# A change to a kernel

A Trainium2 kernel in raw Bass. Each change is traced through the code before it is run; then its result is given, and at the end why.

## The inputs

From the reference program:

~~~python
kernel_name = 'mk_conv_seq_d2_conv_nhwc64_3f072b'
~~~

The reference program's inputs, by name, type and shape:

~~~text
x: float32 [2, 256, 64, 64]
L0_conv_w_theta: float32 [128, 256]
L0_conv_b_theta: float32 [128]
L0_conv_w_phi: float32 [128, 256]
L0_conv_b_phi: float32 [128]
L0_conv_w_g: float32 [128, 256]
L0_conv_b_g: float32 [128]
L0_conv_w_out: float32 [256, 128]
L0_conv_b_out: float32 [256]
L1_conv_norm1_g: float32 [256]
L1_conv_norm1_b: float32 [256]
L1_conv_qkv_w: float32 [768, 256]
L1_conv_qkv_b: float32 [768]
L1_conv_rpb_table: float32 [225, 8]
L1_conv_proj_w: float32 [256, 256]
L1_conv_proj_b: float32 [256]
L1_conv_gaze_w: float32 [9, 9, 1, 256]
L1_conv_gaze_b: float32 [256]
L1_conv_norm2_g: float32 [256]
L1_conv_norm2_b: float32 [256]
L1_conv_fc1_w: float32 [1024, 256]
L1_conv_fc1_b: float32 [1024]
L1_conv_fc2_w: float32 [256, 1024]
L1_conv_fc2_b: float32 [256]
~~~

## The kernel

This version passes the check below. Parts that the changes do not touch are left out, as marked.

~~~python
from contextlib import ExitStack
import concourse.bass as bass
from concourse import mybir
F32 = mybir.dt.float32
BF16 = mybir.dt.bfloat16
ALU = mybir.AluOpType
ACT = mybir.ActivationFunctionType
X = mybir.AxisListType.X
P = 128
B, C, H, W = 2, 256, 64, 64
PIX = H * W
CH = C // 2
KT = C // P
LK = CH * H
HALF = W
CHUNK = 512
ROWS = CHUNK // W
CHUNKS = PIX // CHUNK
GROUP = 512
QT = GROUP // P
GROUPS = LK // GROUP
UNITS = LK // (2 * P)
MAXCH = QT * LK // 512
KCH = LK // 512
TURNS = UNITS // 4 - 1
VX = 2 * W + 1
# ... lines 27 to 33 left out
PADW = W + GK - 1
# ... lines 35 to 40 left out
VEC = {}
_n = 0
for _name, _w in (("b_g", 1), ("b_out", KT), ("norm1_g", KT), ("norm1_b", KT), ("qkv_b", 3 * KT), ("proj_b", KT),
                  ("gaze_b", KT), ("norm2_g", KT), ("norm2_b", KT), ("fc1_b", FT), ("fc2_b", KT)):
    VEC[_name] = _n
    _n += _w
NVEC = _n
def nonlocal_part(nc, x, wqk, bqk, wg, wout, vec, ident, x1):
    with ExitStack() as ctx:
# ... lines 50 to 56 left out
        wout_sb = sb("wout_sb", [P, C])
        vec_sb = sb("vec_sb1", [P, NVEC])
        ident_sb = sb("ident_sb1", [P, P])
        x_ring = sb("x_ring", [P, 2, KT, ROWS, 2, W])
        proj = sb("proj", [P, 2, 2, 2 * CH])
        q1 = sb("q1", [P, LK], BF16)
        q2 = sb("q2", [P, LK], BF16)
# ... lines 64 to 66 left out
        probs = sb("probs", [P, 2, 2 * GROUP])
        p_high = sb("p_high", [P, 4, 2 * GROUP], BF16)
        p_low = sb("p_low", [P, 4, 2 * GROUP], BF16)
        chunk_max = sb("chunk_max", [P, KCH, QT])
        qmax = sb("qmax", [P, QT])
        neg_max = sb("neg_max", [P, QT])
        rden = sb("rden", [P, QT])
        o_high = sb("o_high", [P, QT * W])
        o_low = sb("o_low", [P, QT * W])
        o_grp = sb("o_grp", [P, QT * W])
        x_res = sb("x_res", [P, KT, QT * W])
        y = sb("y", [P, KT, QT * W])
        sT = ctx.enter_context(nc.psum_tensor("sT", [P, 2, 2, 512], F32))
        s_max = ctx.enter_context(nc.psum_tensor("s_max", [P, 2, 512], F32))
        acc = ctx.enter_context(nc.psum_tensor("acc", [P, 2, 512], F32))
        shift_ps, out_ps = s_max[:, 0], s_max[:, 1]
        weights_landed = sem("weights_landed")
        x_landed = [sem("x_landed0"), sem("x_landed1")]
        qk_projected = sem("qk_projected")
        qk_biased = sem("qk_biased")
        high_done = sem("high_done")
        split_done = sem("split_done")
        g_projected = sem("g_projected")
        g_high = sem("g_high")
        g_ready = sem("g_ready")
        kl_zeroed = sem("kl_zeroed")
        max_scored = sem("max_scored")
        max_free = sem("max_free")
        qmax_done = sem("qmax_done")
        neg_ready = sem("neg_ready")
        row_done = sem("row_done")
        row_high = sem("row_high")
        shift_ready = sem("shift_ready")
        scored = sem("scored")
        probs_ready = sem("probs_ready")
        high_ready = sem("high_ready")
        low_ready = sem("low_ready")
        low_ready2 = sem("low_ready2")
        pv_done = sem("pv_done")
        rden_done = sem("rden_done")
        normed = sem("normed")
        out_projected = sem("out_projected")
        res_landed = sem("res_landed")
        y_ready = sem("y_ready")
        y_stored = sem("y_stored")
        LOADS = 6
        block = ctx.enter_context(nc.Block())
        @block.sync
        def _(sp):
            for dst, src in ((wqk_sb[:], wqk.rearrange("(k p) o -> p k o", p=P)), (bqk_sb[:], bqk),
# ... lines 117 to 130 stand in the diff
                        :, :, bass.ts(g, QT * W)]).then_inc(res_landed, 16)
                    sp.wait_ge(y_ready, b * GROUPS + g + 2)
                    sp.dma_start(x1[b].rearrange("(k p) n -> p k n", p=P)[:, :, bass.ts(g, QT * W)],
                                 y[:]).then_inc(y_stored, 16)
            sp.wait_ge(y_stored, 16 * (B * GROUPS + 1))
        @block.tensor
        def _(pe):
            def score_max(n, t, kc, buf):
                pe.wait_ge(max_free, n + 1)
                nc.tensor.matmul(s_max[:, buf], q1[:, bass.ts(t, P)], kh[:, bass.ts(kc, 512)], start=True,
                                 stop=True).then_inc(max_scored, 1)
            def score_t(unit, g, u, buf, free):
                if free:
                    pe.wait_ge(high_ready, unit - 1)
                qs = bass.ts(g, GROUP)
                for k in range(2):
                    ks = bass.ts(2 * u + k, P)
                    nc.tensor.matmul(sT[:, buf, k], kh[:, ks], q1[:, qs], start=True, stop=False)
                    last = nc.tensor.matmul(sT[:, buf, k], kl[:, ks], q2[:, qs], start=False, stop=True)
                last.then_inc(scored, 1)
            def weigh(unit, u, buf, first=False):
                for k, low in enumerate((low_ready, low_ready2)):
                    pe.wait_ge(low, unit + 1)
                    for t in range(QT):
                        out = acc[:, t // 2, (t % 2) * VX:(t % 2 + 1) * VX]
                        cols = slice(k * GROUP + t * P, k * GROUP + (t + 1) * P)
                        nc.tensor.matmul(out, p_high[:, buf, cols], g_sb[:, 2 * u + k, :],
                                         start=first and k == 0 and t % 2 == 0, stop=False, skip_group_check=True)
                        last = nc.tensor.matmul(out[:, 0:W + 1], p_low[:, buf, cols], g_sb[:, 2 * u + k, 0:W + 1],
                                                start=False, stop=False, skip_group_check=True)
                last.then_inc(pv_done, 1)
            def shift_rows(grp):
                pe.wait_ge(neg_ready, grp + 2)
                for t in range(QT):
# ... lines 165 to 187 stand in the diff
                        score_t(u0 + u + 1, g, u + 1, (j + 1) % 2, True)
                        if ahead:
                            for c in (2 * j, 2 * j + 1):
                                score_max(n0 + 8 * i + 8 + c, (g + 1) * QT + c % QT, 2 * i + 2 + c // QT, c % 2)
                        weigh(u0 + u - 1, u - 1, (j + 1) % 4)
                score_t(u0 + UNITS - 1, g, UNITS - 1, 1, True)
                weigh(u0 + UNITS - 3, UNITS - 3, 1)
                if ahead:
# ... lines 196 to 206 stand in the diff
                    for k in range(2):
                        chunk = b * CHUNKS + 2 * i + k
                        pe.wait_ge(x_landed[k], 64 * (b * (CHUNKS // 2) + i) + 64)
                        for hh in range(ROWS // 2):
                            if hh >= 2:
                                pe.wait_ge(qk_biased, chunk * 4 + hh)
                            else:
                                pe.wait_ge(qk_biased, chunk * 4 + 1)
                            for j in range(2):
                                row = 2 * hh + j
                                for kt in range(KT):
                                    xs = x_ring[:, k, kt, row].rearrange("p c w -> p (c w)")
                                    last = nc.tensor.matmul(sT[:, hh % 2, 0, j * 2 * CH:(j + 1) * 2 * CH], xs,
                                                            wqk_sb[:, kt], start=kt == 0, stop=kt == KT - 1)
                            last.then_inc(qk_projected, 1)
                        pe.wait_ge(g_ready, chunk + 1)
                        for kt in range(KT):
                            last = nc.tensor.matmul(s_max[:, 0], wg_sb[:, kt], x_ring[:, k, kt, :, 0], start=kt == 0,
                                                    stop=kt == KT - 1)
                        last.then_inc(g_projected, 1)
                with pe.Fori(0, MAXCH // 8) as i:
                    pe.wait_ge(split_done, (b + 1) * CHUNKS * 4 + 1)
                    pe.wait_ge(g_ready, (b + 1) * CHUNKS + 1)
                    pe.wait_ge(y_ready, b * GROUPS + 1)
# ... lines 231 to 239 stand in the diff
            def exponent(unit, buf, reused, reused_high):
                act.wait_ge(scored, unit + 1)
                if reused:
                    act.wait_ge(low_ready, unit - 1)
                    act.wait_ge(low_ready2, unit - 1)
                src = sT[:, buf % 2].rearrange("p k n -> p (k n)")
                nc.scalar.activation(probs[:, buf % 2], src, ACT.Exp).then_inc(probs_ready, 1)
                if reused_high:
                    act.wait_ge(pv_done, unit - 3)
                nc.scalar.activation(p_high[:, buf], src, ACT.Exp).then_inc(high_ready, 1)
            with act.Fori(0, B) as b:
                with act.Fori(0, CHUNKS) as c:
                    chunk = b * CHUNKS + c
                    for hh in range(ROWS // 2):
                        act.wait_ge(qk_biased, chunk * 4 + hh + 2)
                        pr = proj[:, hh % 2]
                        cols = bass.ds(c * ROWS * CH + hh * 2 * CH, 2 * CH)
                        def two(t, lo=0, hi=P):
                            return t[lo:hi, cols].rearrange("p (r o) -> p r o", r=2)
# ... lines 259 to 265 stand in the diff
                    u0 = (b * GROUPS + g) * UNITS
                    for u in range(4):
                        exponent(u0 + u, u, u >= 2, False)
                    with act.Fori(0, TURNS) as i:
                        for k in range(4):
# ... lines 271 to 277 stand in the diff
                for buf in range(4):
                    pool.wait_ge(high_ready, 4 * i + buf + 1)
                    nc.gpsimd.tensor_tensor(p_low[:, buf, GROUP:], probs[:, buf % 2, GROUP:], p_high[:, buf, GROUP:],
                                            ALU.subtract).then_inc(low_ready2, 1)
        @block.vector
        def _(dve):
            def maximum(n0, c, buf):
                dve.wait_ge(max_scored, n0 + c + 1)
                nc.vector.tensor_reduce(chunk_max_flat[:, bass.ds(c, 1)], s_max[:, buf], X,
                                        ALU.max).then_inc(max_free, 1)
            def low_probs(unit, buf):
                dve.wait_ge(high_ready, unit + 1)
                nc.vector.tensor_tensor(p_low[:, buf, 0:GROUP], probs[:, buf % 2, 0:GROUP], p_high[:, buf, 0:GROUP],
                                        ALU.subtract).then_inc(low_ready, 1)
            def negate(grp):
                dve.wait_ge(max_free, 2 + (grp + 1) * MAXCH)
                dve.wait_ge(neg_ready, grp + 1)
# ... lines 295 to 316 stand in the diff
                    for j in range(4):
                        low_probs(u0 + 4 * i + 1 + j, (j + 1) % 4)
                        for c in (2 * j, 2 * j + 1):
                            look(8 * i + 8 + c, c % 2)
                low_probs(u0 + UNITS - 3, 1)
                if ahead:
# ... lines 323 to 330 stand in the diff
                    return a.rearrange("p (b t w) -> p b t w", b=2, t=2)
                for bank in range(2):
                    last = nc.vector.reciprocal(rden[:, 2 * bank:2 * bank + 2].unsqueeze(2), outs[:, bank, :, W:W + 1])
                last.then_inc(rden_done, 1)
                dve.wait_ge(rden_done, 3 * grp + 1)
                scale = tiles(rden[:]).to_broadcast([P, 2, 2, W])
                nc.vector.tensor_tensor(tiles(o_low[:]), outs[:, :, :, W + 1:VX], scale, ALU.mult).then_inc(rden_done, 1)
# ... lines 338 to 351 stand in the diff
            nc.vector.memset(chunk_max[:, 1], 0.0).then_inc(max_free, 1)
            nc.vector.memset(g_sb[:, :, W:W + 1], 1.0)
            nc.vector.memset(kl[HALF:P, :].bitcast(F32), 0.0).then_inc(kl_zeroed, 1)
            dve.wait_ge(kl_zeroed, 1)
            nc.vector.memset(kl[HALF:HALF + 1, :], 1.0)
            nc.vector.memset(kl[HALF + 32:HALF + 33, :], 1.0)
            with dve.Fori(0, B) as b:
                nc.vector.memset(q2[HALF:P, :].bitcast(F32), 0.0)
                with dve.Fori(0, CHUNKS) as c:
                    chunk = b * CHUNKS + c
                    def bias(hh):
                        dve.wait_ge(split_done, chunk * 4 + (hh if hh >= 2 else 1))
                        dve.wait_ge(qk_projected, chunk * 4 + hh + 1)
                        nc.vector.tensor_tensor(proj[:, hh % 2], sT[:, hh % 2, 0].rearrange("p (r o) -> p r o", r=2),
                                                bqk_sb[:].unsqueeze(1).to_broadcast([P, 2, 2 * CH]),
                                                ALU.add).then_inc(qk_biased, 1)
                    def low(hh):
                        dve.wait_ge(high_done, chunk * 4 + hh + 1)
                        cols = bass.ds(c * ROWS * CH + hh * 2 * CH, 2 * CH)
                        pr = proj[:, hh % 2]
                        ql = q1[HALF:P, cols].rearrange("p (r o) -> p r o", r=2)
                        nc.vector.tensor_tensor(ql, pr[HALF:P, :, 0:CH], ql, ALU.subtract)
                        nc.vector.tensor_tensor(kl[0:HALF, cols].rearrange("p (r o) -> p r o", r=2),
                                                pr[0:HALF, :, CH:2 * CH],
                                                kh[0:HALF, cols].rearrange("p (r o) -> p r o", r=2),
                                                ALU.subtract).then_inc(split_done, 1)
                    bias(0)
                    bias(1)
                    low(0)
                    bias(2)
                    low(1)
                    bias(3)
                    low(2)
                    low(3)
                    dve.wait_ge(g_high, chunk + 1)
                    rows = g_sb[:, bass.ts(c, ROWS)]
                    nc.vector.scalar_tensor_tensor(rows[:, :, W + 1:VX], s_max[:, 0].rearrange("p (r w) -> p r w", w=W),
                                                   vec_sb[:, VEC["b_g"]:VEC["b_g"] + 1], rows[:, :, 0:W],
                                                   ALU.add, ALU.subtract).then_inc(g_ready, 1)
                with dve.Fori(0, MAXCH // 2) as i:
# ... lines 392 to 401 stand in the diff
            return ctx.enter_context(nc.sbuf_tensor("window_" + name, shape, dt))
        def sem(name):
            return ctx.enter_context(nc.semaphore("window_" + name))
        PAIRS = CHUNK // P
        qkvw_sb = sb("qkvw_sb", [P, KT, 3 * C])
        bv_sb = sb("bv_sb", [P, C])
        rpb_sb = sb("rpb_sb", [P, HP * WS * WS])
        vec_sb = sb("vec_sb2", [P, NVEC])
        ident_sb = sb("ident_sb2", [P, P])
        mean_w = sb("mean_w", [P, P])
        eps = sb("eps", [P, 1])
        x_in = sb("x_in", [P, 2, KT, CHUNK])
        xc = sb("xc", [P, KT, CHUNK])
        sq = sb("sq", [P, KT, CHUNK])
        std = sb("std", [P, CHUNK])
        rstd = sb("rstd", [P, CHUNK])
        xh = sb("xh", [P, KT, CHUNK])
        xn = sb("xn", [P, KT, CHUNK])
        qm = sb("qm", [P, KT, 2, W // WS, 2, WS * WS])
        qb4 = sb("qb4", [P, KT])
        k_sb = sb("k_sb", [P, KT, CHUNK])
        vt = sb("vt", [P, 2, 4, C])
        att = sb("att", [P, PAIRS, CHUNK])
        amax = sb("amax", [P, PAIRS, NH])
        den = sb("den", [P, PAIRS, NH])
        rden = sb("rden2", [P, PAIRS, NH])
        attT = sb("attT", [P, 2, CHUNK])
        o_sb = sb("o_sb", [P, 2, KT, CHUNK])
        def bank(name):
            return ctx.enter_context(nc.psum_tensor("window_" + name, [P, 512], F32))
        pj = [bank("pj0"), bank("pj1")]
        sc = [bank("sc0"), bank("sc1")]
        tp = [bank("tp0"), bank("tp1")]
        ob = [bank("ob0"), bank("ob1")]
        weights_landed = sem("weights_landed2")
        setup_done = sem("setup_done")
        x_landed = [sem("xin_landed0"), sem("xin_landed1")]
        mean_done = sem("mean_done")
        centered = sem("centered")
# ... lines 441 to 467 left out
        TILES = B * CHUNKS
        def v(name, kt=0):
            return vec_sb[:, VEC[name] + kt:VEC[name] + kt + 1]
        def win(t):
            return t.rearrange("p (c r s) -> p r c s", c=W // WS, r=WS)
# ... lines 473 to 478 left out
        def _(sp):
            for dst, src in ((vec_sb[:], vec), (qkvw_sb[:], qkvw.rearrange("(k p) o -> p k o", p=P)), (bv_sb[:], bv),
                             (rpb_sb[:], rpb), (ident_sb[:], ident)):
                sp.dma_start(dst, src).then_inc(weights_landed, 16)
            def load(b, i, k):
                sp.dma_start(x_in[:, k], x1[b].rearrange("(k p) n -> p k n", p=P)[
                    :, :, bass.ts(i, CHUNK)]).then_inc(x_landed[k], 16)
            def pair(b, i, following):
                for k in range(2):
                    n = b * CHUNKS + 2 * i + k
                    if following:
                        sp.wait_ge(centered, n + 2)
                        load(following[0], 2 * following[1] + k, k)
                    sp.wait_ge(vt_ready, n * 2 + 4)
                    rows = v_img[b].rearrange("q (r i) (s c) n -> i c r s q n", i=WS, c=WS)[bass.ds(2 * i + k, 1)]
                    for c in range(W // WS):
                        half = slice(64 * (c % 2), 64 * (c % 2) + 64)
                        for q in range(4):
                            sp.dma_start(rows[0, c, :, :, q], vt[half, k, c // 2, 64 * q:64 * q + 64]).then_inc(
                                v_stored[k], 16)
            load(0, 0, 0)
            load(0, 1, 1)
            for b in range(B):
                with sp.Fori(0, CHUNKS // 2 - 1) as i:
                    pair(b, i, (b, i + 1))
                pair(b, CHUNKS // 2 - 1, (b + 1, 0) if b + 1 < B else None)
            for k in range(2):
                sp.wait_ge(v_stored[k], 16 * 32 * (TILES // 2) + 1)
                sp.wait_ge(o_stored[k], 16 * (TILES // 2) + 1)
        @block.gpsimd
        def _(pool):
            for s, free in ((centered, 1), (scaled, 1), (xn_ready, 1), (vt_ready, 2), (o_copied, 1), (att_biased, 2),
                            (transposed, PAIRS), (attT_ready, 2), (attended, 2), (v_stored[0], 1), (v_stored[1], 1),
                            (o_stored[0], 1), (o_stored[1], 1)):
                pool.sem_inc(s, free)
            with pool.Fori(0, TILES) as n:
# ... lines 515 to 530 left out
        def _(pe):
            def mean(j, k):
                pe.wait_ge(x_landed[k], 16 * (j + 1))
# ... lines 534 to 541 left out
            def qkv(n):
# ... lines 543 to 548 left out
                for ct in range(KT):
                    project(pj[ct], ct * P)
                for ct in range(KT):
                    project(tp[ct], C + ct * P)
# ... lines 553 to 575 left out
            def weigh(n, k, p):
                pe.wait_ge(attT_ready, n * PAIRS + p + 3)
                if p == 0:
                    pe.wait_ge(o_copied, n + 1)
                pe.sem_inc(weighing, 1)
                for w in range(2):
                    for h in range(NH):
                        r = h % 4
                        col = (p * KT + h // 4) * 64
                        last = nc.tensor.matmul(ob[w][32 * r:32 * r + 32, col:col + 64],
                                                vt[64 * w:64 * w + 64, k, p, v_col(h):v_col(h) + HD],
                                                attT[64 * w:64 * w + 64, p % 2, h * 64:(h + 1) * 64],
                                                start=True, stop=True)
                last.then_inc(attended, 1)
            def chunk(n, k, following):
                for ct in range(KT):
                    pe.wait_ge(q_ready[ct], n + 1)
                    pe.wait_ge(k_ready[ct], n + 1)
# ... lines 594 to 604 left out
                weigh(n, k, 0)
                turn(n, 2)
                weigh(n, k, 1)
                turn(n, 3)
                weigh(n, k, 2)
                weigh(n, k, 3)
# ... lines 611 to 617 left out
            with pe.Fori(0, TILES // 2 - 1) as j:
                chunk(2 * j, 0, j)
                chunk(2 * j + 1, 1, j + 1)
            chunk(TILES - 2, 0, TILES // 2 - 1)
            chunk(TILES - 1, 1, None)
        @block.scalar
        def _(act):
# ... lines 625 to 652 left out
            def outputs(n, j, k):
# ... lines 654 to 662 left out
                act.dma_start(o_att.rearrange("b i (k p) n -> (b i) p k n", p=P)[bass.ds(n, 1)].squeeze(0),
                              o_sb[:, k]).then_inc(o_stored[k], 16)
            def chunk(n, j, k, following):
# ... lines 666 to 688 left out
            with act.Fori(0, TILES // 2 - 1) as j:
                for k in range(2):
                    chunk(2 * j + k, j, k, True)
            chunk(TILES - 2, TILES // 2 - 1, 0, True)
            chunk(TILES - 1, TILES // 2 - 1, 1, False)
        @block.vector
        def _(dve):
# ... lines 696 to 709 left out
            def queries_keys_values(n, j, k):
                dve.wait_ge(projected, n * SLOTS + 2)
                for r in range(4):
                    rows = slice(32 * r, 32 * r + 32)
                    last = nc.vector.tensor_scalar(qm_head(rows, 1, r), pj[1][rows, :].rearrange(
                        "p (c t) -> p c t", c=WS), SCALE, qb4[rows, 1:2], ALU.mult, ALU.add)
                last.then_inc(q_ready[1], 1)
                dve.wait_ge(projected, n * SLOTS + 4)
                nc.vector.tensor_scalar(k_sb[:, 1], tp[1][:], v("qkv_b", 3), None, ALU.add).then_inc(k_ready[1], 1)
                dve.wait_ge(v_stored[k], 16 * 32 * j + 1)
                for h in range(2):
                    dve.wait_ge(projected, n * SLOTS + 5 + h)
                    nc.vector.tensor_tensor(vt[:, k, 2 * h:2 * h + 2], pj[h][:].rearrange("p (q c) -> p q c", q=2),
                                            bv_sb[:].unsqueeze(1).to_broadcast([P, 2, C]),
                                            ALU.add).then_inc(vt_ready, 1)
            def by_window(a):
                return a.rearrange("p (h w m) -> p h w m", h=HP, w=2)
            def bias_and_max(n, p):
                dve.wait_ge(att_scored, n * PAIRS + p + 1)
                dve.wait_ge(transposed, n * PAIRS + p + 1)
                nc.vector.tensor_tensor(by_window(att[:, p]), by_window(sc[p % 2][:]),
                                        rpb_sb[:].rearrange("p (h m) -> p h m", h=HP).unsqueeze(2)
                                        .to_broadcast([P, HP, 2, WS * WS]), ALU.add).then_inc(att_biased, 1)
# ... lines 733 to 735 left out
            def denominators(n, p):
                dve.wait_ge(exped, n * PAIRS + p + 1)
                nc.vector.tensor_reduce(den[:, p], att[:, p].rearrange("p (g m) -> p g m", g=NH),
                                        X, ALU.add).then_inc(den_done, 1)
                dve.wait_ge(den_done, n * PAIRS + p + 1)
                nc.vector.reciprocal(rden[:, p], den[:, p]).then_inc(rden_done, 1)
            def chunk(n, k, following):
# ... lines 743 to 759 left out
            nc.vector.tensor_scalar(qb4[:], vec_sb[:, VEC["qkv_b"]:VEC["qkv_b"] + KT], SCALE, None,
# ... lines 761 to 765 left out
            with dve.Fori(0, TILES // 2 - 1) as j:
                chunk(2 * j, 0, j)
                chunk(2 * j + 1, 1, j + 1)
            chunk(TILES - 2, 0, TILES // 2 - 1)
            chunk(TILES - 1, 1, None)
def conv_part(nc, v_img, taps, gz):
    with ExitStack() as ctx:
# ... lines 773 to 776 left out
        v_sb = sb("v_sb", [P, 2, B, PADW, 2 * QC])
        band = sb("band", [P, BANDS, KT, 4, GE, H])
        v_ch = sb("v_ch", [P, 2, KT, 4, B, PADW])
        conv = [ctx.enter_context(nc.psum_tensor(f"conv{k}", [P, 4, B * W], F32)) for k in range(2)]
# ... lines 781 to 791 left out
        def _(sp):
            with sp.Fori(0, GROUPS8 // BANDS) as t:
                for s in range(BANDS):
                    sp.wait_ge(convolved, t * BANDS + s + 1)
                    for kt in range(KT):
                        for half in range(2):
                            line = taps[bass.ds(kt * P + (t * BANDS + s) * 4, 1), half, 0:1]
                            src = bass.AP(tensor=line.tensor, offset=line.offset,
                                          ap=[[1, H], [2 * LINE, 4 * GE], [1, H]])
                            sp.dma_start(band[64 * half:64 * half + 64, s, kt].rearrange("p c e h -> p (c e) h"),
                                         src).then_inc(band_landed[s], 16)
        @block.gpsimd
        def _(pool):
            for s, n in ((convolved, BANDS), (gz_copied, 2)):
                pool.sem_inc(s, n)
# ... lines 807 to 809 left out
        def _(act):
            def load(q):
                for b in range(B):
                    for half in range(2):
                        at = GK // 2 - half
                        act.dma_start(v_sb[64 * half:64 * half + 64, q % 2, b, at:at + W],
                                      v_img[b, q]).then_inc(v_landed[q % 2], 16)
            act.wait_ge(padding_done, 2)
            load(0)
            load(1)
            for q in range(4):
                act.wait_ge(v_landed[q % 2], 64 * (q // 2 + 1))
                with act.Fori(0, PERQ // 2) as j:
                    for s in range(2):
                        act.wait_ge(convolved, q * PERQ + 2 * j + s + BANDS - 1)
                        for kt in range(KT):
                            src = v_sb[:, q % 2, :, :, kt * QC:(kt + 1) * QC].rearrange("p b w c -> p c (b w)")
                            last = nc.scalar.activation(v_ch[:, s, kt].rearrange("p c b w -> p c (b w)"),
                                                        src[:, bass.ds(8 * j + 4 * s, 4)], ACT.Identity)
                        last.then_inc(v_split, 1)
                if q + 2 < 4:
                    act.wait_ge(v_split, (q + 1) * PERQ)
                    load(q + 2)
        @block.tensor
        def _(pe):
            with pe.Fori(0, GROUPS8 // BANDS) as t:
                for s in range(BANDS):
# ... lines 837 to 840 left out
                    pe.sem_inc(convolving, 1)
                    for c in range(4):
                        for kt in range(KT):
                            for e in range(GE):
                                last = nc.tensor.matmul(conv[s % 2][64 * kt:64 * kt + 64, c],
                                                        band[:, s, kt, c, e], v_ch[:, s % 2, kt, c, :, 2 * e:2 * e + W],
# ... lines 847 to 849 left out
        def _(dve):
            with dve.Fori(0, GROUPS8 // 2) as j:
                for s in range(2):
                    dve.wait_ge(convolved, 2 * j + s + 1 + BANDS)
                    nc.vector.tensor_copy(gz[:, bass.ds(8 * j + 4 * s, 4)], conv[s][:]).then_inc(gz_copied, 1)
def turn_part(nc, gz, o_att, flip, osum):
    with ExitStack() as ctx:
# ... lines 857 to 862 left out
        N = B * W // 4
        block = ctx.enter_context(nc.Block())
        @block.sync
        def _(sp):
            sp.dma_start(flip_sb[:], flip).then_inc(flip_landed, 16)
            for b in range(B):
                for kt in range(KT):
                    sp.dma_start(osum[:, kt, b * PIX:(b + 1) * PIX].rearrange("p (i n) -> p i n", i=CHUNKS),
# ... lines 871 to 882 left out
        def _(dve):
            dve.wait_ge(o_landed, 16 * B * KT)
            for n in range(N):
                b, w = divmod(4 * n, W)
                dve.wait_ge(turned_done, n + 1)
                for kt in range(KT):
                    o = osum[:, kt, b * PIX:(b + 1) * PIX].rearrange("p (i r w) -> p w r i", i=WS, r=WS)[:, w:w + 4]
                    last = nc.vector.tensor_tensor(o, turned[n % 4][:, :, kt].rearrange("p w (r i) -> p w r i", i=WS),
                                                   o, ALU.add)
                last.then_inc(added, 1)
def mlp_part(nc, x1, osum, projw, fc1w, fc2w, vec, out):
    with ExitStack() as ctx:
# ... lines 895 to 901 left out
        vec_sb = sb("vec_sb2", [P, NVEC])
        mean_w = sb("mean_w", [P, P])
        eps = sb("eps", [P, 1])
        x_in = sb("x_in", [P, 2, KT, CHUNK])
        xc = sb("xc", [P, KT, CHUNK])
        sq = sb("sq", [P, KT, CHUNK])
        std = sb("std", [P, CHUNK])
        rstd = sb("rstd", [P, CHUNK])
        xh = sb("xh", [P, KT, CHUNK])
        xn = sb("xn", [P, 2, KT, CHUNK])
        x2 = sb("x2", [P, 2, KT, CHUNK])
        hid = sb("hid", [P, FT, CHUNK])
        y = sb("y2", [P, KT, CHUNK])
# ... lines 915 to 922 left out
        x_landed = [sem("xin_landed0"), sem("xin_landed1")]
# ... lines 924 to 931 left out
        out_projected = sem("out_projected2")
# ... lines 933 to 936 left out
        y_ready = sem("y_ready2")
        y_stored = sem("y_stored2")
        LOADS = 4
        def v(name, kt=0):
            return vec_sb[:, VEC[name] + kt:VEC[name] + kt + 1]
        def o_rows(kt, n):
            return osum[:, kt].rearrange("p (i r s c) -> p i r c s", i=B * CHUNKS, r=WS, s=WS)[
                :, bass.ds(n, 1)].squeeze(1)
        block = ctx.enter_context(nc.Block())
        @block.sync
        def _(sp):
            for dst, src in ((vec_sb[:], vec), (projw_sb[:], projw.rearrange("(k p) o -> p k o", p=P)),
                             (fc1w_sb[:], fc1w.rearrange("(k p) o -> p k o", p=P)),
                             (fc2w_sb[:], fc2w.rearrange("(k p) o -> p k o", p=P))):
                sp.dma_start(dst, src).then_inc(weights_landed, 16)
            def load(b, i, k):
                sp.dma_start(x_in[:, k], x1[b].rearrange("(k p) n -> p k n", p=P)[
                    :, :, bass.ts(i, CHUNK)]).then_inc(x_landed[k], 16)
            def pair(b, i, following):
                for k in range(2):
                    n = b * CHUNKS + 2 * i + k
                    if following:
                        nb, ni = following
                        sp.wait_ge(x2_ready, n + 2)
                        load(nb, 2 * ni + k, k)
                    sp.wait_ge(y_ready, n + 2)
                    sp.dma_start(out[b].rearrange("(k p) n -> p k n", p=P)[:, :, bass.ts(2 * i + k, CHUNK)],
                                 y[:]).then_inc(y_stored, 16)
            load(0, 0, 0)
            load(0, 1, 1)
            for b in range(B):
                with sp.Fori(0, CHUNKS // 2 - 1) as i:
                    pair(b, i, (b, i + 1))
                pair(b, CHUNKS // 2 - 1, (b + 1, 0) if b + 1 < B else None)
            sp.wait_ge(y_stored, 16 * (B * CHUNKS + 1))
        @block.gpsimd
        def _(pool):
            for s in (centered, scaled, xn_ready, x2_ready, y_ready, fc2_done):
                pool.sem_inc(s, 1)
            pool.sem_inc(y_stored, 16)
        @block.tensor
        def _(pe):
            def project(n):
                for ct in range(KT):
                    for kt in range(KT):
                        last = nc.tensor.matmul(pj[ct][:], projw_sb[:, kt, ct * P:(ct + 1) * P],
                                                o_rows(kt, n), start=kt == 0, stop=kt == KT - 1)
                last.then_inc(out_projected, 1)
# ... lines 985 to 995 left out
            def chunk(n, k, following):
# ... lines 997 to 1003 left out
                def fc2(ft):
                    if ft == 0:
                        pe.wait_ge(y_ready, n + 1)
                    pe.wait_ge(hid_ready, n * FT + ft + 3)
                    for ct in range(KT):
                        last = nc.tensor.matmul(ob[ct][:], fc2w_sb[:, ft, ct * P:(ct + 1) * P], hid[:, ft],
# ... lines 1010 to 1031 left out
            with pe.Fori(0, B * CHUNKS // 2 - 1) as j:
                for k in range(2):
                    chunk(2 * j + k, k, True)
            chunk(B * CHUNKS - 2, 0, True)
            chunk(B * CHUNKS - 1, 1, False)
        @block.scalar
        def _(act):
            act.sem_inc(hid_ready, 2)
# ... lines 1040 to 1053 left out
            def chunk(n, k, following):
# ... lines 1055 to 1070 left out
            with act.Fori(0, B * CHUNKS // 2 - 1) as j:
                for k in range(2):
                    chunk(2 * j + k, k, True)
            chunk(B * CHUNKS - 2, 0, True)
            chunk(B * CHUNKS - 1, 1, False)
        @block.vector
        def _(dve):
# ... lines 1078 to 1080 left out
            def norm(n, j, k):
                dve.wait_ge(out_projected, n + 1)
                dve.wait_ge(x_landed[k], 16 * (j + 1))
                for ct in range(KT):
                    last = nc.vector.scalar_tensor_tensor(x2[:, k, ct], pj[ct][:], v("proj_b", ct), x_in[:, k, ct],
                                                          ALU.add, ALU.add)
# ... lines 1087 to 1099 left out
            def chunk(n, k, following):
                if following is not None:
                    dve.wait_ge(y_ready, n + 1)
                    norm(n + 1, following, 1 - k)
                dve.wait_ge(fc2_done, n + 2)
                dve.wait_ge(y_stored, 16 * n + 16)
                for ct in range(KT):
                    last = nc.vector.scalar_tensor_tensor(y[:, ct], ob[ct][:], v("fc2_b", ct), x2[:, k, ct],
                                                          ALU.add, ALU.add)
                last.then_inc(y_ready, 1)
            norm(0, 0, 0)
            with dve.Fori(0, B * CHUNKS // 2 - 1) as j:
                chunk(2 * j, 0, j)
                chunk(2 * j + 1, 1, j + 1)
            chunk(B * CHUNKS - 2, 0, B * CHUNKS // 2 - 1)
            chunk(B * CHUNKS - 1, 1, None)
def program(nc, x, wqk, bqk, wg, wout, vec, ident, qkvw, bv, rpb, projw, taps, flip, fc1w, fc2w, out):
    x1 = nc.dram_tensor("x1_scratch", (B, C, PIX), F32).ap()
    nonlocal_part(nc, x, wqk, bqk, wg, wout, vec, ident, x1)
    v_img = nc.dram_tensor("v_scratch", (B, 4, H, W, 2 * QC), F32).ap()
    o_att = nc.dram_tensor("o_scratch", (B, CHUNKS, C, CHUNK), F32).ap()
    window_part(nc, x1, qkvw, bv, rpb, vec, ident, v_img, o_att)
    with ExitStack() as ctx:
        gz = ctx.enter_context(nc.sbuf_tensor("gz", [P, P, B * W], F32))
        conv_part(nc, v_img, taps, gz)
        osum = ctx.enter_context(nc.sbuf_tensor("osum", [P, KT, B * PIX], F32))
        turn_part(nc, gz, o_att, flip, osum)
        mlp_part(nc, x1, osum, projw, fc1w, fc2w, vec, out)
def kernel(**inputs):
# ... lines 1129 to 1133 left out
    def cols(v):
        return v.reshape(-1, P).T
    vec = np.concatenate([cols(v) for v in (
        a[L0 + "b_g"], a[L0 + "b_out"], a[L1 + "norm1_g"], a[L1 + "norm1_b"], a[L1 + "qkv_b"], a[L1 + "proj_b"],
# ... lines 1138 to 1146 left out
    arrays = {
        "x": a["x"].reshape(B, C, PIX),
# ... lines 1149 to 1169 left out
    args.append(nc.dram_tensor("out_x", (B, C, PIX), F32, kind="ExternalOutput").ap())
    program(nc, *args)
    r = run_bass_kernel_spmd(nc, [fed], core_ids=[0])
    return r.results[0]["out_x"].reshape(B, C, H, W)
~~~

## The check

Each version is built for the chip and then run in the instruction-level simulator with its race detector on. The run must end, and the outputs must be finite and agree with the reference within bounds. A version can fail by a data race, a semaphore race, a deadlock, NaN or inf, wrong values, a read of memory that it has not written, or a refusal by the build. The simulator fills memory that was never written with NaN and refuses most reads of bytes that still belong to an earlier tile. The race detector takes semaphore waits and drains, with what follows from them, as order. Queue order serves between TensorE's matmuls and transposes, except in the row-tile case below; on another engine it does not order a compute instruction's write after an earlier compute instruction's read, whatever the distance. It also counts as data races, when nothing orders them, two engines on one PSUM bank and 32-partition quadrant, reads included; two matmuls from different row tiles of one tiling mode into one bank and quadrant; and two Pool instructions in which different Q7 cores both read or both write the same 16 partitions, the cores being counted from each operand's start partition. A wait on an engine's compute instruction covers its earlier compute instructions. Most reads of SBUF or PSUM bytes last written under another tensor's name are refused, padding included.

## Change 1, to the kernel above

~~~diff
--- before.py
+++ after.py
@@ -117,14 +117,19 @@
                              (wg_sb[:], wg.rearrange("(k p) o -> p k o", p=P)), (wout_sb[:], wout),
                              (vec_sb[:], vec), (ident_sb[:], ident)):
                 sp.dma_start(dst, src).then_inc(weights_landed, 16)
-            with sp.Fori(0, B) as b:
-                with sp.Fori(0, CHUNKS // 2) as i:
-                    for k in range(2):
-                        sp.wait_ge(g_projected, b * CHUNKS + 2 * i + 1)
-                        for kt in range(KT):
-                            for copy in range(2):
-                                sp.dma_start(x_ring[:, k, kt, :, copy], x[b, kt * P:(kt + 1) * P, bass.ts(
-                                    2 * i + k, CHUNK)].rearrange("p (r w) -> p r w", w=W)).then_inc(x_landed[k], 16)
+            def load(b, i):
+                for k in range(2):
+                    sp.wait_ge(g_projected, b * CHUNKS + 2 * i + k + 1)
+                    for kt in range(KT):
+                        for copy in range(2):
+                            sp.dma_start(x_ring[:, k, kt, :, copy], x[b, kt * P:(kt + 1) * P, bass.ts(
+                                2 * i + k, CHUNK)].rearrange("p (r w) -> p r w", w=W)).then_inc(x_landed[k], 16)
+            load(0, 0)
+            for b in range(B):
+                with sp.Fori(1, CHUNKS // 2) as i:
+                    load(b, i)
+                if b + 1 < B:
+                    load(b + 1, 0)
                 with sp.Fori(0, GROUPS) as g:
                     sp.wait_ge(y_ready, b * GROUPS + g + 1)
                     sp.dma_start(x_res[:], x[b].rearrange("(k p) n -> p k n", p=P)[
@@ -165,23 +170,31 @@
                     last = nc.tensor.matmul(shift_ps[:, t * P:(t + 1) * P], neg_max[:, t:t + 1].to_broadcast([P, P]),
                                             ident_sb[:], start=True, stop=True)
                 last.then_inc(row_done, 1)
-            def group(grp, g, ahead):
+            def start(grp, g):
+                pe.wait_ge(shift_ready, grp + 1)
+                score_t(grp * UNITS, g, 0, 0, False)
+                score_t(grp * UNITS + 1, g, 1, 1, False)
+            def project_out(grp):
+                pe.wait_ge(normed, grp + 2)
+                for ct in range(KT):
+                    last = nc.tensor.matmul(out_ps[:, ct * QT * W:(ct + 1) * QT * W], wout_sb[:, ct * P:(ct + 1) * P],
+                                            o_grp[:], start=True, stop=True)
+                last.then_inc(out_projected, 1)
+            def group(grp, g, first, ahead):
                 n0 = (grp + 1) * MAXCH
                 def look(c):
                     if ahead:
                         score_max(n0 + c, (g + 1) * QT + c % QT, c // QT, c % 2)
-                pe.wait_ge(shift_ready, grp + 1)
                 u0 = grp * UNITS
-                score_t(u0, g, 0, 0, False)
-                score_t(u0 + 1, g, 1, 1, False)
+                if not first:
+                    project_out(grp - 1)
+                score_t(u0 + 2, g, 2, 0, True)
                 pe.wait_ge(y_ready, grp + 1)
                 for c in range(4):
                     look(c)
-                score_t(u0 + 2, g, 2, 0, True)
+                weigh(u0, 0, 0, first=True)
                 for c in range(4, 8):
                     look(c)
-                pe.wait_ge(normed, grp + 1)
-                weigh(u0, 0, 0, first=True)
                 with pe.Fori(0, TURNS) as i:
                     for j in range(4):
                         u = 4 * i + 2 + j
@@ -196,11 +209,9 @@
                     shift_rows(grp + 1)
                 weigh(u0 + UNITS - 2, UNITS - 2, 2)
                 weigh(u0 + UNITS - 1, UNITS - 1, 3)
-                pe.wait_ge(normed, grp + 2)
-                for ct in range(KT):
-                    last = nc.tensor.matmul(out_ps[:, ct * QT * W:(ct + 1) * QT * W], wout_sb[:, ct * P:(ct + 1) * P],
-                                            o_grp[:], start=True, stop=True)
-                last.then_inc(out_projected, 1)
+                if ahead:
+                    start(grp + 1, g + 1)
+            pe.sem_inc(g_projected, 2)
             pe.wait_ge(weights_landed, 16 * LOADS)
             with pe.Fori(0, B) as b:
                 with pe.Fori(0, CHUNKS // 2) as i:
@@ -231,9 +242,12 @@
                     for c in range(8):
                         score_max(b * GROUPS * MAXCH + 8 * i + c, c % QT, 2 * i + c // QT, c % 2)
                 shift_rows(b * GROUPS)
-                with pe.Fori(0, GROUPS - 1) as g:
-                    group(b * GROUPS + g, g, True)
-                group(b * GROUPS + GROUPS - 1, GROUPS - 1, False)
+                start(b * GROUPS, 0)
+                group(b * GROUPS, 0, True, True)
+                with pe.Fori(1, GROUPS - 1) as g:
+                    group(b * GROUPS + g, g, False, True)
+                group(b * GROUPS + GROUPS - 1, GROUPS - 1, False, False)
+                project_out(b * GROUPS + GROUPS - 1)
         @block.scalar
         def _(act):
             act.wait_ge(weights_landed, 16 * LOADS)
@@ -259,7 +273,7 @@
                         nc.scalar.copy(two(q1), pr[:, :, 0:CH])
                         nc.scalar.copy(two(kh), pr[:, :, CH:2 * CH])
                         nc.scalar.copy(two(q2, 0, HALF), pr[0:HALF, :, 0:CH]).then_inc(high_done, 1)
-                    act.wait_ge(g_projected, chunk + 2)
+                    act.wait_ge(g_projected, chunk + 3)
                     nc.scalar.activation(g_sb[:, bass.ts(c, ROWS), 0:W], s_max[:, 0].rearrange("p (r w) -> p r w", w=W),
                                          ACT.Identity, bias=vec_sb[:, VEC["b_g"]:VEC["b_g"] + 1]).then_inc(g_high, 1)
                 with act.Fori(0, GROUPS) as g:
@@ -271,7 +285,7 @@
                             exponent(u0 + 4 * i + 4 + k, k, True, True)
         @block.gpsimd
         def _(pool):
-            for s in (qk_biased, split_done, g_ready, g_projected, normed, neg_ready, y_ready):
+            for s in (qk_biased, split_done, g_ready, normed, neg_ready, y_ready):
                 pool.sem_inc(s, 1)
             pool.sem_inc(y_stored, 16)
             with pool.Fori(0, B * GROUPS * UNITS // 4) as i:
@@ -295,22 +309,34 @@
                 nc.vector.tensor_reduce(qmax[:], chunk_max[:].rearrange("p k t -> p t k"), X, ALU.max).then_inc(qmax_done, 1)
                 dve.wait_ge(qmax_done, grp + 1)
                 nc.vector.tensor_scalar(neg_max[:], qmax[:], -1.0, None, ALU.mult).then_inc(neg_ready, 1)
-            def write_shift(grp, g):
+            def write_shift_high(grp, g):
+                dve.wait_ge(row_done, grp + 1)
+                nc.vector.tensor_copy(q2[HALF:P, bass.ts(g, GROUP)], shift_ps[HALF:P, :]).then_inc(row_high, 1)
+            def write_shift_low(grp, g):
                 cols = bass.ts(g, GROUP)
-                dve.wait_ge(row_done, grp + 1)
-                nc.vector.tensor_copy(q2[HALF:P, cols], shift_ps[HALF:P, :]).then_inc(row_high, 1)
                 dve.wait_ge(row_high, grp + 1)
                 nc.vector.tensor_tensor(q2[HALF + 32:P, cols], shift_ps[HALF + 32:P, :], q2[HALF + 32:P, cols],
                                         ALU.subtract).then_inc(shift_ready, 1)
-            def group(grp, g, ahead):
+            def residual(grp):
+                dve.wait_ge(out_projected, grp + 1)
+                dve.wait_ge(res_landed, 16 * (grp + 1))
+                dve.wait_ge(y_stored, 16 * grp + 16)
+                for ct in range(KT):
+                    last = nc.vector.scalar_tensor_tensor(
+                        y[:, ct], out_ps[:, ct * QT * W:(ct + 1) * QT * W],
+                        vec_sb[:, VEC["b_out"] + ct:VEC["b_out"] + ct + 1], x_res[:, ct], ALU.add, ALU.add)
+                last.then_inc(y_ready, 1)
+            def group(grp, g, first, ahead):
                 n0 = (grp + 1) * MAXCH
                 u0 = grp * UNITS
                 def look(c, buf):
                     if ahead:
                         maximum(n0, c, buf)
+                if not first:
+                    residual(grp - 1)
+                low_probs(u0, 0)
                 for c in range(4):
                     look(c, c % 2)
-                low_probs(u0, 0)
                 for c in range(4, 8):
                     look(c, c % 2)
                 with dve.Fori(0, TURNS) as i:
@@ -323,8 +349,10 @@
                     negate(grp + 1)
                 low_probs(u0 + UNITS - 2, 2)
                 if ahead:
-                    write_shift(grp + 1, g + 1)
+                    write_shift_high(grp + 1, g + 1)
                 low_probs(u0 + UNITS - 1, 3)
+                if ahead:
+                    write_shift_low(grp + 1, g + 1)
                 dve.wait_ge(pv_done, (grp + 1) * UNITS)
                 outs = acc[:, :, 0:2 * VX].rearrange("p b (t w) -> p b t w", t=2)
                 def tiles(a):
@@ -338,14 +366,6 @@
                 nc.vector.tensor_tensor(tiles(o_high[:]), outs[:, :, :, 0:W], scale, ALU.mult).then_inc(rden_done, 1)
                 dve.wait_ge(rden_done, 3 * grp + 3)
                 nc.vector.tensor_tensor(o_grp[:], o_high[:], o_low[:], ALU.add).then_inc(normed, 1)
-                dve.wait_ge(out_projected, grp + 1)
-                dve.wait_ge(res_landed, 16 * (grp + 1))
-                dve.wait_ge(y_stored, 16 * grp + 16)
-                for ct in range(KT):
-                    last = nc.vector.scalar_tensor_tensor(
-                        y[:, ct], out_ps[:, ct * QT * W:(ct + 1) * QT * W],
-                        vec_sb[:, VEC["b_out"] + ct:VEC["b_out"] + ct + 1], x_res[:, ct], ALU.add, ALU.add)
-                last.then_inc(y_ready, 1)
             chunk_max_flat = chunk_max[:].rearrange("p k t -> p (k t)")
             dve.wait_ge(weights_landed, 16 * LOADS)
             nc.vector.memset(chunk_max[:, 0], 0.0).then_inc(max_free, 1)
@@ -392,10 +412,13 @@
                     for k in range(2):
                         maximum(b * GROUPS * MAXCH, 2 * i + k, k)
                 negate(b * GROUPS)
-                write_shift(b * GROUPS, 0)
-                with dve.Fori(0, GROUPS - 1) as g:
-                    group(b * GROUPS + g, g, True)
-                group(b * GROUPS + GROUPS - 1, GROUPS - 1, False)
+                write_shift_high(b * GROUPS, 0)
+                write_shift_low(b * GROUPS, 0)
+                group(b * GROUPS, 0, True, True)
+                with dve.Fori(1, GROUPS - 1) as g:
+                    group(b * GROUPS + g, g, False, True)
+                group(b * GROUPS + GROUPS - 1, GROUPS - 1, False, False)
+                residual(b * GROUPS + GROUPS - 1)
 def window_part(nc, x1, qkvw, bv, rpb, vec, ident, v_img, o_att):
     with ExitStack() as ctx:
         def sb(name, shape, dt=F32):
~~~

### Trace

**Step 1. The diff, hunk by hunk.**
- SP: the `Fori` over b becomes a Python loop; `load(b, i)` waits `g_projected` n+1 per slot; `load(0, 0)` and `load(b + 1, 0)` are issued early. Touches `x_ring`, `x_landed`.
- PE: `start` (shift wait, scores of units 0 and 1) and `project_out` are split out. In `group`, `project_out(grp - 1)` moves into the next group, `score_t(u0 + 2)` moves up, and the `normed` wait before `weigh(u0, first=True)` goes.
- PE end of group: `start(grp + 1, g + 1)`. `pe.sem_inc(g_projected, 2)` is added, and the group loop is peeled into first, 1..14 and last.
- ACT: `g_projected` wait becomes chunk + 3. Pool: its `g_projected` increment goes.
- DVE: the shift is split into high and low, `residual` moves to the next group, `low_probs(u0)` moves before the maxima, and the loop is peeled.

Constants: CHUNKS 8, GROUPS 16, UNITS 32, MAXCH 64, TURNS 7. `sT` has 4 banks, `s_max` 2 (bank 0 shift, bank 1 `out_ps`), `acc` 2.

**Step 2. x_ring and g_projected.** Chunk n = 8b+2i+k waits for n+1, and the count is 2 plus the projections done. n=0 and n=1 need 1 and 2, met by PE's initial 2. n=2 needs 3, so chunk 0 is projected. n=8 needs 9, so chunks 0..6 are done, and slot 0 last held chunk 6. n=9 needs 10, so chunk 7 is done. The g matmul follows the qk matmuls that read the same slot in PE's queue, and matmuls complete in order. ACT's chunk+3 equals 2 plus chunk+1 projections. PE is now the only incrementer, so no other increment can meet these waits.

**Step 3. x_landed counts.** Each load adds 4×16 = 64 per slot. PE waits 64·(4b+i)+64. Can two loads of one slot be in flight together? The load of n waits for the projection of n-2, before which PE waited for that slot's full 64. They cannot mix.

**Step 4. SP progress.** `load(1, 0)` waits only for batch 0 projections (counts 9 and 10), which need nothing from the residual loop. The group loop ends on `y_ready` 17, from `residual(15)`. Only then is `load(1, 1)` issued, waiting for 11, i.e. chunk 8 projected. PE can project chunks 8 and 9 from data already loaded. No cycle.

**Step 5. Scores from start(grp+1): is sT free?** `score_t(..., free=False)` has no `high_ready` wait. PE has just run `weigh(u0 + UNITS - 1, UNITS - 1, 3)`, which waits `low_ready` and `low_ready2` at unit+1. Both producers waited `high_ready` unit+1, so both exponents of units 30 and 31 have finished. `sT` is free.

**Step 6. p_high and probs at the group boundary.** `exponent(u0 + u, u, u >= 2, False)` has no `pv_done` wait. Unit u0's `scored` comes from a matmul queued behind weigh 30 and 31, and a wait on it covers those. All four `p_high`/`p_low` buffers have been read by PE. DVE's and Pool's reads of `probs` are covered by the low waits in weigh 31. Units 2 and 3 wait low counts unit-1, that is unit-2 subtracted, the same `probs` slot.

**Step 7. acc after the removed normed wait.** For grp = 1, `project_out(0)` waits `normed` 2 (one initial plus group 0) before `weigh(u0, 0, 0, first=True)`. DVE's reads of `acc` end before that, because the `o_grp` add waits `rden_done` 3·grp+3. For grp = 16 with first=True, `project_out(15)` had waited `normed` 17 earlier on PE. Every case is covered.

**Step 8. s_max bank 1.** `project_out(grp - 1)` writes bank 1. Earlier readers are the maxima; `shift_rows(grp)` waited `neg_ready` grp+2, and `negate` waited all MAXCH maxima (`max_free` 2 + (grp+1)·MAXCH). The next writer is look 1, after `pe.wait_ge(y_ready, grp + 1)`: one initial plus grp residuals, so `residual(grp-1)` has read it. In batch 1 the first `score_max` sits after `y_ready` 17.

**Step 9. s_max bank 0.** The shift is read by `write_shift_high` and `write_shift_low`. Between them PE runs only `weigh` into `acc`, then `start` waits `shift_ready` grp+1. Look 0 and batch 1's g projection come later. The low write over `q2[96:128]` waits `row_high`; PE's reads of the preceding group use other columns.

**Step 10. DVE self-hazards.** Does the o_low write of group grp follow the `o_grp` add's read in grp-1? The old order had an `out_projected` wait between; now `residual(grp - 1)` opens the group with `dve.wait_ge(out_projected, grp)`, and PE's matmul behind it waited `normed`. The same wait frees `o_grp` from PE's read. `chunk_max` overwrites follow the `qmax_done` wait. `y` is guarded by `y_stored` 16·grp+16, and `x_res` by SP's `y_ready` wait.

**Step 11. Deadlock at a boundary.** DVE: low 30, shift high (needs `row_done`), low 31, shift low, wait `pv_done`. PE: `shift_rows` (needs the negate ahead of low 30), weigh 30, weigh 31, `start` (needs shift low), `project_out` (needs `normed`). DVE's shift low precedes its `pv_done` wait, and weigh 31 precedes `start`. Then `residual` needs `out_projected` and `res_landed` 16·grp; SP loads `x_res` at `y_ready` grp, already reached. PE's `score_t(u0 + 2)` waits `high_ready` u0+1, which ACT reaches from `start`'s score alone.

**Step 12. First units of a group.** DVE: residual, low 0, maxima 0..7, then loop low 1, maxima 8 and 9. PE: looks 0..3, weigh 0, looks 4..7, score 3, looks 8 and 9, weigh 1. Look 2 waits for maximum 0, behind low 0, which needs only ACT. Score 3 waits for exponent 1. A middle trip keeps its old order. In the last group no looks or shift are issued, and `project_out(15)` pairs with `residual(15)`.

**Step 13. Peeling and batch change.** Groups 0, 1..14 and 15 are covered once each on PE and DVE; ACT's loop and `scored` counts are unchanged. Batch 1's overwrites of `q1`, `kh` and `g_sb` follow DVE's `qk_biased`, issued after `residual(15)`, itself behind `project_out(15)` and all batch 0 matmuls. No new operand or memory kind appears. On DVE the context lines show `negate` ahead of low 30.

**Step 14. Weighing.** No fault was found. The riskiest new access is the exponent of a new group's units into `p_high` and `probs` without a buffer wait. It is closed by `start(grp + 1, g + 1)` standing after `weigh(u0 + UNITS - 1, UNITS - 1, 3)` on PE. The next riskiest is `acc`, closed by `pe.wait_ge(normed, grp + 2)` in `project_out`. The version is expected to pass.

Verdict before the run: it passes the check (chance of passing: 88 in 100).

### Result

The version passed the check.

## Why change 1 passed

A near version failed with a semaphore race:

~~~text
SemaphoreRace: PE (I-263) increments semaphore 107:g_projected from 2 to 3 and is not ordered after SP (I-64)'s wait for it >= 2, which can be met by Pool (I-1932) (incremented it to 2) and also by this update: on hardware the wait may pass after either.
~~~

From that version to this one:

~~~diff
--- before.py
+++ after.py
@@ -212,4 +212,5 @@
                 if ahead:
                     start(grp + 1, g + 1)
+            pe.sem_inc(g_projected, 2)
             pe.wait_ge(weights_landed, 16 * LOADS)
             with pe.Fori(0, B) as b:
@@ -285,7 +286,6 @@
         @block.gpsimd
         def _(pool):
-            for s in (qk_biased, split_done, g_ready, g_projected, normed, neg_ready, y_ready):
+            for s in (qk_biased, split_done, g_ready, normed, neg_ready, y_ready):
                 pool.sem_inc(s, 1)
-            pool.sem_inc(g_projected, 1)
             pool.sem_inc(y_stored, 16)
             with pool.Fori(0, B * GROUPS * UNITS // 4) as i:
~~~

The weak point is how `x_ring` starts. `load(0, 0)` now waits `g_projected` for 1 and then 2. Of SP's two ring loads, chunk 0's projection needs only the first, through `x_landed[0]`, and none of its other waits depends on SP's second wait, so nothing orders it after that wait.

In the near version Pool supplied both initial increments. SP's first wait proves only one of them, so its wait for 2 could be met by Pool's second or by PE's projection of chunk 0. The message names this pair: PE's step "from 2 to 3" against SP's wait for ">= 2", which Pool "(incremented it to 2)" can also meet. The checker's rule comes from the message: a wait must not be open to two increments that nothing orders.

Here `pe.sem_inc(g_projected, 2)` stands first in PE's stream, and Pool's list no longer holds `g_projected`. Every increment is then PE's, in program order, so a count of 2 always means the initial grant.

The kernel before the change kept a Pool increment safely. Both slots of its first pair waited for 1, so SP's first wait already proved Pool's only increment. PE's first projection came after that wait through `x_landed[0]`.

The removed `normed` wait is replaced by `pe.wait_ge(normed, grp + 2)` in `project_out`, ahead of the next group's first `weigh`.

On a chip. No chip run of this version is shown, and a pass in the simulator leaves that open.

The trace in hindsight. Step 2 decided the semaphore question: "PE is now the only incrementer", with initial count 2 and waits 1 and 2. It did not spell out that chunk 0's projection is unordered with SP's wait for 2, which is what the near run shows.

Steps 5 to 9 recount correctly: `start` follows weigh 31, `project_out(0)` waits `normed` 2, and look 1 follows `y_ready` grp+1. The pass agrees with these, and with the no-cycle findings of steps 4, 11 and 12. Step 14 ranked the unguarded exponents and `acc` as riskiest, while the only failure a run shows nearby was in the initial counts. Step 13 took DVE's order of `negate` and low 30 from the diff's context.

To carry over. When a ring's initial credit is raised so that successive slots wait for successive counts, check whether the consumer's first real increment can meet a wait meant for a credit posted by another engine. Credits posted first by the consumer itself with `sem_inc`, as here, are ordered with it.
